# A change to a kernel

A Trainium2 kernel in Tile for eight cores. Each change is traced through the code before it is run; then its result is given, and at the end why.

## The inputs

From the reference program:

~~~python
kernel_name = 'mk_flamingo_gated_d1_seqx_r2_9a48d0'
~~~

The reference program's inputs, by name, type and shape, before any split over the cores:

~~~text
x: bfloat16 [16, 224, 512]
ctx_1024: bfloat16 [16, 750, 512]
g_xattn: bfloat16 [1]
g_ffn: bfloat16 [1]
L0_ffn_gate_w: bfloat16 [512, 8]
L0_ffn_w1: bfloat16 [8, 512, 256]
L0_ffn_w2: bfloat16 [8, 256, 512]
L0_ffn_w3: bfloat16 [8, 512, 256]
~~~

## The kernel

This version passes the check below.

~~~python
import numpy as np
import concourse.bass as bass
from concourse import mybir
from concourse.masks import make_identity
from concourse.libnrt import (
    PhysicalAddress,
    get_dma_mask_from_physical,
    logical_to_physical_core_id,
)
BF = mybir.dt.bfloat16
F32 = mybir.dt.float32
U32 = mybir.dt.uint32
AF = mybir.ActivationFunctionType
OP = mybir.AluOpType
EPS = 1e-5
TP = 112
NT = 4
D = 512
S = 750
SP = 125
SJ = 6
NE = 8
H = 256
def input_shard_spec():
    c = ("core_a", "core_b", "hbm")
    return {"x": (c, None, None), "ctx_1024": (c, None, None)}
def send_to_rank0(tc, cc, dst_of, src, sem):
    for arm in tc.SwitchCoreId([mybir.EngineType.Pool], n=256):
        rank = arm.logical % 8
        if rank == 0:
            cc.wait_entry_barrier(synchronizes=[dst_of(0)])
            cc.wait_inc(sem, 4 * 16 - 16 + 4 * 8, acquire=[dst_of(r) for r in range(8)])
            continue
        me = int(arm) % 128
        target = logical_to_physical_core_id(
            arm.logical - rank, arm.node_id_4, trn_type="TRN2"
        )
        pa = PhysicalAddress.from_phys(target, node_id=arm.node_id_4)
        cc.remote_dma(
            dst_of(rank),
            src,
            remote_sem=sem,
            pid=pa.pnc,
            routing_id=pa.rid,
            dma_engine_mask=get_dma_mask_from_physical(me, target),
        )
def layernorm_stats(nc, pool, x_ap, n):
    st = pool.tile([TP, 6], F32, name="bnst")
    mv = pool.tile([TP, 2], F32, name="bnmv")
    rs = pool.tile([TP, 1], F32, name="rstd")
    nc.vector.bn_stats(st[:], x_ap)
    nc.vector.bn_aggr(mv[:], st[:])
    return mv
def kernel(tc, ins, outs):
    nc = tc.nc
    x, ctx = ins["x"], ins["ctx_1024"]
    gx, gf, gw = ins["g_xattn"], ins["g_ffn"], ins["L0_ffn_gate_w"]
    w1, w2, w3 = ins["L0_ffn_w1"], ins["L0_ffn_w2"], ins["L0_ffn_w3"]
    out = outs[0]
    pid = nc.sync.partition_id()
    with (
        tc.sbuf_pool(name="big", bufs=1) as big,
        tc.sbuf_pool(name="work", bufs=3) as work,
        tc.sbuf_pool(name="small", bufs=4) as small,
    ):
        x_sb = big.tile([TP, 2, 2, D], BF, name="x_sb")
        ctx_sb = big.tile([SP, 2, SJ, D], BF, name="ctx_sb")
        w13_sb = big.tile([128, NE, 2, 4, H], BF, name="w13_sb")
        w2_sb = big.tile([128, NE, 2, D], BF, name="w2_sb")
        gw_sb = big.tile([128, 4, NE], BF, name="gw_sb")
        g_in = big.tile([128, 2], BF, name="g_in")
        tg = big.tile([128, 2], F32, name="tg")
        recv = big.tile([TP, NT, 8, D], BF, name="recv")
        x1 = big.tile([TP, NT, D], F32, name="x1")
        xnT = big.tile([128, 4, NT, TP], BF, name="xnT")
        ctxT = big.tile([128, 2, SJ, 4, SP], BF, name="ctxT")
        aT = big.tile([SP, 2, SJ, 2, TP], BF, name="aT")
        x2T = big.tile([128, NT, 4, TP], BF, name="x2T")
        scale = big.tile([TP, NT, NE], F32, name="scale")
        ident = big.tile([128, 128], BF, name="ident")
        eps_c = big.tile([128, 1], F32, name="eps_c")
        mhalf = big.tile([128, 1], F32, name="mhalf")
        for b in range(2):
            nc.sync.dma_start(out=x_sb[:, b], in_=x[b].rearrange("(p c) d -> p c d", c=2))
        for b in range(2):
            nc.sync.dma_start(
                out=ctx_sb[:, b], in_=ctx[b].rearrange("(p j) d -> p j d", j=SJ)
            )
        nc.scalar.dma_start(out=g_in[:, 0:1], in_=gx[:].to_broadcast((128, 1)))
        nc.scalar.dma_start(out=g_in[:, 1:2], in_=gf[:].to_broadcast((128, 1)))
        nc.scalar.dma_start(out=gw_sb[:], in_=gw[:, :].rearrange("(p c) e -> p c e", c=4))
        for e in range(NE):
            nc.sync.dma_start(out=w13_sb[:, e, 0], in_=w1[e].rearrange("(p c) h -> p c h", c=4))
            nc.sync.dma_start(out=w13_sb[:, e, 1], in_=w3[e].rearrange("(p c) h -> p c h", c=4))
            nc.sync.dma_start(out=w2_sb[:, e], in_=w2[e].rearrange("(p c) d -> p c d", c=2))
        make_identity(nc, ident[:])
        nc.vector.memset(eps_c[:], EPS)
        nc.vector.memset(mhalf[:], -0.5)
        nc.scalar.activation(tg[:], g_in[:], AF.Tanh)
        with tc.collective(
            replica_groups=[list(range(8))], shared_outs=[recv[:]], sems=NT
        ) as cc:
            with (
                tc.psum_pool(name="psT", bufs=2) as psT,
                tc.psum_pool(name="psH", bufs=2) as psH,
                tc.psum_pool(name="psY", bufs=2) as psY,
            ):
                def norm(dst, src):
                    st = small.tile([TP, 6], F32, name="st")
                    mv = small.tile([TP, 2], F32, name="mv")
                    ve = small.tile([TP, 1], F32, name="ve")
                    rs = small.tile([TP, 1], F32, name="rs")
                    nc.vector.bn_stats(st[:], src)
                    nc.vector.bn_aggr(mv[:], st[:])
                    nc.vector.tensor_scalar_add(ve[:], mv[:, 1:2], EPS)
                    nc.gpsimd.tensor_tensor(rs[:], ve[:], mhalf[:TP], OP.pow)
                    nc.vector.tensor_scalar(
                        dst, src, mv[:, 0:1], rs[:], OP.subtract, OP.mult
                    )
                for i in range(NT):
                    b, c = divmod(i, 2)
                    xn = work.tile([TP, D], BF, name="xn")
                    norm(xn[:], x_sb[:, b, c])
                    pt = psT.tile([128, 4, TP], BF, name="pt")
                    for k in range(4):
                        nc.tensor.transpose(pt[:, k], xn[:, k * 128 : (k + 1) * 128], ident[:TP, :TP])
                    nc.vector.tensor_copy(xnT[:, :, i], pt[:])
                for b in range(2):
                    for j in range(SJ):
                        pc = psT.tile([128, 4, 128], BF, name="pc")
                        for k in range(4):
                            nc.tensor.transpose(
                                pc[:, k, :SP], ctx_sb[:, b, j, k * 128 : (k + 1) * 128], ident[:SP, :SP]
                            )
                        if j % 2:
                            nc.vector.tensor_copy(ctxT[:, b, j], pc[:, :, :SP])
                        else:
                            nc.scalar.copy(ctxT[:, b, j], pc[:, :, :SP])
                    for j2 in range(SJ // 2):
                        ph = psH.tile([SP, 2, 2 * TP], F32, name="ph")
                        for jj in range(2):
                            for k in range(4):
                                nc.tensor.matmul(
                                    ph[:, jj],
                                    lhsT=ctxT[:, b, 2 * j2 + jj, k],
                                    rhs=xnT[:, k, 2 * b : 2 * b + 2],
                                    start=(k == 0),
                                    stop=(k == 3),
                                )
                        nc.scalar.activation(
                            aT[:, b, 2 * j2 : 2 * j2 + 2].rearrange("p j c t -> p (j c t)"),
                            ph[:].rearrange("p j t -> p (j t)"),
                            AF.Gelu_apprx_tanh,
                        )
                    for c in range(2):
                        i = 2 * b + c
                        py = psY.tile([TP, D], F32, name="py")
                        for j in range(SJ):
                            nc.tensor.matmul(
                                py[:],
                                lhsT=aT[:, b, j, c],
                                rhs=ctx_sb[:, b, j],
                                start=(j == 0),
                                stop=(j == SJ - 1),
                            )
                        nc.vector.scalar_tensor_tensor(
                            x1[:, i], py[:], tg[:TP, 0:1], x_sb[:, b, c], OP.mult, OP.add
                        )
                        x2 = work.tile([TP, D], BF, name="x2")
                        norm(x2[:], x1[:, i])
                        pt = psT.tile([128, 4, TP], BF, name="pt")
                        x2v = x2[:].rearrange("p (q c) -> p q c", c=4)
                        for k in range(4):
                            nc.tensor.transpose(pt[:, k], x2v[:, :, k], ident[:TP, :TP])
                        nc.vector.tensor_copy(x2T[:, i], pt[:])
                        pl = psY.tile([TP, NE], F32, name="py")
                        for k in range(4):
                            nc.tensor.matmul(
                                pl[:],
                                lhsT=x2T[:, i, k],
                                rhs=gw_sb[:, k],
                                start=(k == 0),
                                stop=(k == 3),
                            )
                        lg = small.tile([TP, NE], F32, name="lg")
                        mx = small.tile([TP, 8], F32, name="mx")
                        nm = small.tile([TP, 1], F32, name="nm")
                        ex = small.tile([TP, NE], F32, name="ex")
                        sm = small.tile([TP, 1], F32, name="sm")
                        rsm = small.tile([TP, 1], F32, name="rsm")
                        msk = small.tile([TP, NE], F32, name="msk")
                        nc.vector.tensor_copy(lg[:], pl[:])
                        nc.vector.max(mx[:], lg[:])
                        nc.vector.tensor_scalar_mul(nm[:], mx[:, 0:1], -1.0)
                        nc.scalar.activation(ex[:], lg[:], AF.Exp, bias=nm[:], accum_out=sm[:])
                        nc.vector.reciprocal(rsm[:], sm[:])
                        nc.vector.tensor_scalar(
                            msk[:], lg[:], mx[:, 1:2], rsm[:], OP.is_ge, OP.mult
                        )
                        nc.vector.tensor_mul(scale[:, i], ex[:], msk[:])
            with (
                tc.psum_pool(name="psF", bufs=2) as psF,
                tc.psum_pool(name="psG", bufs=2) as psG,
                tc.psum_pool(name="psO", bufs=2) as psO,
            ):
                for i in range(NT):
                    b, c = divmod(i, 2)
                    po = psO.tile([TP, D], F32, name="po")
                    for e in range(NE):
                        pf = psF.tile([TP, 2, H], F32, name="pf")
                        for k in range(4):
                            nc.tensor.matmul(
                                pf[:],
                                lhsT=x2T[:, i, k],
                                rhs=w13_sb[:, e, :, k],
                                start=(k == 0),
                                stop=(k == 3),
                            )
                        sl = work.tile([TP, H], BF, name="sl")
                        g = work.tile([TP, H], BF, name="g")
                        nc.scalar.activation(sl[:], pf[:, 0], AF.Silu, scale=scale[:, i, e : e + 1])
                        nc.vector.scalar_tensor_tensor(
                            g[:], pf[:, 1], scale[:, i, e : e + 1], sl[:], OP.mult, OP.mult
                        )
                        pg = psG.tile([128, 2, TP], BF, name="pg")
                        gv = g[:].rearrange("p (q c) -> p q c", c=2)
                        for k in range(2):
                            nc.tensor.transpose(pg[:, k], gv[:, :, k], ident[:TP, :TP])
                        gT = work.tile([128, 2, TP], BF, name="gT")
                        nc.vector.tensor_copy(gT[:], pg[:])
                        for k in range(2):
                            nc.tensor.matmul(
                                po[:],
                                lhsT=gT[:, k],
                                rhs=w2_sb[:, e, k],
                                start=(e == 0 and k == 0),
                                stop=(e == NE - 1 and k == 1),
                            )
                    o = work.tile([TP, D], BF, name="o")
                    nc.vector.scalar_tensor_tensor(
                        o[:], po[:], tg[:TP, 1:2], x1[:, i], OP.mult, OP.add
                    )
                    ov = out.rearrange("(r b) (p c) d -> b c p r d", b=2, c=2)
                    send_to_rank0(tc, cc, lambda r: recv[:, i, r], o[:], cc.sems[i])
                    nc.vector.tensor_copy(recv[:, i, 0], o[:])
                    nc.sync.dma_start(out=ov[b, c], in_=recv[:, i], cond=(pid == 0))
~~~

## The check

Each version is built for the chip and then run in the instruction-level simulator with its race detector on. The run must end, and the outputs must be finite and agree with the reference within bounds. A version can fail by a data race, a semaphore race, a deadlock, NaN or inf, wrong values, a read of memory that it has not written, or a refusal by the build. The simulator fills memory that was never written with NaN and refuses most reads of bytes that still belong to an earlier tile. Tile gives a tile its slot at its first write; tiles of one tag take their slots in the order in which the code first writes them, while other ready work may be reordered; a deadlock over slots is found when the kernel is built.

## Change 1, to the kernel above

~~~diff
--- before.py
+++ after.py
@@ -10,6 +10,10 @@
 BF = mybir.dt.bfloat16
 F32 = mybir.dt.float32
 U32 = mybir.dt.uint32
+U16 = mybir.dt.uint16
+I32 = mybir.dt.int32
+F16 = mybir.dt.float16
+AX = mybir.AxisListType
 AF = mybir.ActivationFunctionType
 OP = mybir.AluOpType
 EPS = 1e-5
@@ -21,6 +25,9 @@
 SJ = 6
 NE = 8
 H = 256
+CAP = 112
+HALF = 4 * CAP
+NIDX = 450
 def input_shard_spec():
     c = ("core_a", "core_b", "hbm")
     return {"x": (c, None, None), "ctx_1024": (c, None, None)}
@@ -44,13 +51,6 @@
             routing_id=pa.rid,
             dma_engine_mask=get_dma_mask_from_physical(me, target),
         )
-def layernorm_stats(nc, pool, x_ap, n):
-    st = pool.tile([TP, 6], F32, name="bnst")
-    mv = pool.tile([TP, 2], F32, name="bnmv")
-    rs = pool.tile([TP, 1], F32, name="rstd")
-    nc.vector.bn_stats(st[:], x_ap)
-    nc.vector.bn_aggr(mv[:], st[:])
-    return mv
 def kernel(tc, ins, outs):
     nc = tc.nc
     x, ctx = ins["x"], ins["ctx_1024"]
@@ -62,6 +62,10 @@
         tc.sbuf_pool(name="big", bufs=1) as big,
         tc.sbuf_pool(name="work", bufs=3) as work,
         tc.sbuf_pool(name="small", bufs=4) as small,
+        tc.psum_pool(name="psA", bufs=2) as psA,
+        tc.psum_pool(name="psB", bufs=2) as psB,
+        tc.psum_pool(name="psC", bufs=2) as psC,
+        tc.psum_pool(name="psD", bufs=2) as psD,
     ):
         x_sb = big.tile([TP, 2, 2, D], BF, name="x_sb")
         ctx_sb = big.tile([SP, 2, SJ, D], BF, name="ctx_sb")
@@ -72,175 +76,373 @@
         tg = big.tile([128, 2], F32, name="tg")
         recv = big.tile([TP, NT, 8, D], BF, name="recv")
         x1 = big.tile([TP, NT, D], F32, name="x1")
+        x2 = big.tile([TP, NT, D], BF, name="x2")
         xnT = big.tile([128, 4, NT, TP], BF, name="xnT")
         ctxT = big.tile([128, 2, SJ, 4, SP], BF, name="ctxT")
         aT = big.tile([SP, 2, SJ, 2, TP], BF, name="aT")
         x2T = big.tile([128, NT, 4, TP], BF, name="x2T")
         scale = big.tile([TP, NT, NE], F32, name="scale")
+        rank = big.tile([TP, NT, NE], F32, name="rank")
+        yT = [big.tile([128, 4, 2 * HALF + 1], BF, name=f"yT{b}") for b in range(2)]
+        idx = big.tile([128, 2, 2, 32], U16, name="idx")
+        flag = big.tile([1, 2], F32, name="flag")
+        flagi = big.tile([1, 1], I32, name="flagi")
         ident = big.tile([128, 128], BF, name="ident")
-        eps_c = big.tile([128, 1], F32, name="eps_c")
-        mhalf = big.tile([128, 1], F32, name="mhalf")
-        for b in range(2):
-            nc.sync.dma_start(out=x_sb[:, b], in_=x[b].rearrange("(p c) d -> p c d", c=2))
-        for b in range(2):
-            nc.sync.dma_start(
-                out=ctx_sb[:, b], in_=ctx[b].rearrange("(p j) d -> p j d", j=SJ)
-            )
+        mhalf = big.tile([128, 2], F32, name="mhalf")
+        ebase = big.tile([TP, 2, NE], F32, name="ebase")
+        iota8 = big.tile([TP, NE], F32, name="iota8")
+        iotac = big.tile([TP, CAP], BF, name="iotac")
+        ubase = big.tile([TP, 2, 4], F32, name="ubase")
+        upper = big.tile([TP, TP], BF, name="upper")
+        ones = big.tile([TP, TP], BF, name="ones")
+        wrapi = big.tile([TP, 8, 16], F32, name="wrapi")
+        wrapA = big.tile([TP, 128], F16, name="wrapA")
+        wrapB = big.tile([TP, 7], F32, name="wrapB")
+        nc.sync.dma_start(out=x_sb[:, 0], in_=x[0].rearrange("(p c) d -> p c d", c=2))
+        cv = [ctx[b].rearrange("(p j) d -> p j d", j=SJ) for b in range(2)]
+        nc.sync.dma_start(out=ctx_sb[:, 0, 0:2], in_=cv[0][:, 0:2])
+        nc.sync.dma_start(out=ctx_sb[:, 0, 2:6], in_=cv[0][:, 2:6])
+        nc.sync.dma_start(out=x_sb[:, 1], in_=x[1].rearrange("(p c) d -> p c d", c=2))
+        nc.sync.dma_start(out=ctx_sb[:, 1], in_=cv[1])
         nc.scalar.dma_start(out=g_in[:, 0:1], in_=gx[:].to_broadcast((128, 1)))
         nc.scalar.dma_start(out=g_in[:, 1:2], in_=gf[:].to_broadcast((128, 1)))
-        nc.scalar.dma_start(out=gw_sb[:], in_=gw[:, :].rearrange("(p c) e -> p c e", c=4))
+        nc.scalar.dma_start(out=gw_sb[:], in_=gw[:, :].rearrange("(c p) e -> p c e", c=4))
         for e in range(NE):
-            nc.sync.dma_start(out=w13_sb[:, e, 0], in_=w1[e].rearrange("(p c) h -> p c h", c=4))
-            nc.sync.dma_start(out=w13_sb[:, e, 1], in_=w3[e].rearrange("(p c) h -> p c h", c=4))
-            nc.sync.dma_start(out=w2_sb[:, e], in_=w2[e].rearrange("(p c) d -> p c d", c=2))
+            nc.sync.dma_start(out=w13_sb[:, e, 0], in_=w1[e].rearrange("(c p) h -> p c h", c=4))
+            nc.sync.dma_start(out=w13_sb[:, e, 1], in_=w3[e].rearrange("(c p) h -> p c h", c=4))
+            nc.sync.dma_start(out=w2_sb[:, e], in_=w2[e].rearrange("(c p) d -> p c d", c=2))
         make_identity(nc, ident[:])
-        nc.vector.memset(eps_c[:], EPS)
         nc.vector.memset(mhalf[:], -0.5)
+        nc.vector.memset(ebase[:], float(np.e))
         nc.scalar.activation(tg[:], g_in[:], AF.Tanh)
+        nc.vector.memset(ones[:], 1.0)
+        nc.gpsimd.affine_select(
+            out=upper[:], in_=ones[:], pattern=[[1, TP]], compare_op=OP.is_gt,
+            fill=0.0, base=0, channel_multiplier=-1,
+        )
+        imp = dict(allow_small_or_imprecise_dtypes=True)
+        nc.gpsimd.iota(iota8[:], pattern=[[1, NE]], base=0, channel_multiplier=0, **imp)
+        nc.gpsimd.iota(iotac[:], pattern=[[1, CAP]], base=0, channel_multiplier=0, **imp)
+        nc.gpsimd.iota(
+            ubase[:], pattern=[[HALF + 1, 2], [CAP, 4]], base=-HALF, channel_multiplier=0, **imp
+        )
+        nc.gpsimd.iota(wrapi[:], pattern=[[0, 8], [1, 16]], base=TP, channel_multiplier=-1, **imp)
+        nc.gpsimd.tensor_scalar(
+            wrapA[:], wrapi[:].rearrange("p a b -> p (a b)"), 16.0, 0.0, OP.mod, OP.is_equal
+        )
+        nc.vector.memset(wrapB[:], 1.0)
+        nc.gpsimd.affine_select(
+            out=wrapB[:], in_=wrapB[:], pattern=[[-16, 7]], compare_op=OP.is_ge,
+            fill=0.0, base=0, channel_multiplier=1,
+        )
+        nc.gpsimd.affine_select(
+            out=wrapB[:], in_=wrapB[:], pattern=[[16, 7]], compare_op=OP.is_ge,
+            fill=0.0, base=15, channel_multiplier=-1,
+        )
+        nc.vector.memset(idx[:], 0)
+        for b in range(2):
+            nc.vector.memset(yT[b][:, :, HALF : HALF + 1], 0.0)
+        def norm2(b, dst, src):
+            st = small.tile([TP, 2, 6], F32, name="st")
+            mv = small.tile([TP, 2, 2], F32, name="mv")
+            ve = small.tile([TP, 2], F32, name="ve")
+            rs = small.tile([TP, 2], F32, name="rs")
+            for c in range(2):
+                nc.vector.bn_stats(st[:, c], src(c))
+                nc.vector.bn_aggr(mv[:, c], st[:, c])
+            nc.vector.tensor_scalar_add(ve[:], mv[:, :, 1], EPS)
+            nc.gpsimd.tensor_tensor(rs[:], ve[:], mhalf[:TP], OP.pow)
+            for c in range(2):
+                nc.vector.tensor_scalar(
+                    dst(c), src(c), mv[:, c, 0:1], rs[:, c : c + 1], OP.subtract, OP.mult
+                )
+        def stage_a(b):
+            xn = work.tile([TP, 2, D], BF, name="xn")
+            norm2(b, lambda c: xn[:, c], lambda c: x_sb[:, b, c])
+            for c in range(2):
+                pt = psD.tile([128, 4, TP], BF, name="pd")
+                for k in range(4):
+                    nc.tensor.transpose(pt[:, k], xn[:, c, k * 128 : (k + 1) * 128], ident[:TP, :TP])
+                nc.vector.tensor_copy(xnT[:, :, 2 * b + c], pt[:])
+            for j in range(SJ):
+                pc = psA.tile([128, 4, 128], BF, name="pa")
+                for k in range(4):
+                    nc.tensor.transpose(
+                        pc[:, k, :SP], ctx_sb[:, b, j, k * 128 : (k + 1) * 128], ident[:SP, :SP]
+                    )
+                if j % 2:
+                    nc.vector.tensor_copy(ctxT[:, b, j], pc[:, :, :SP])
+                else:
+                    nc.scalar.copy(ctxT[:, b, j], pc[:, :, :SP])
+            for j2 in range(SJ // 2):
+                ph = psB.tile([SP, 2, 2 * TP], F32, name="pb")
+                for jj in range(2):
+                    for k in range(4):
+                        nc.tensor.matmul(
+                            ph[:, jj],
+                            lhsT=ctxT[:, b, 2 * j2 + jj, k],
+                            rhs=xnT[:, k, 2 * b : 2 * b + 2],
+                            start=(k == 0),
+                            stop=(k == 3),
+                        )
+                nc.scalar.activation(
+                    aT[:, b, 2 * j2 : 2 * j2 + 2].rearrange("p j c t -> p (j c t)"),
+                    ph[:].rearrange("p j t -> p (j t)"),
+                    AF.Gelu_apprx_tanh,
+                )
+            for c in range(2):
+                py = psC.tile([TP, D], F32, name="pc")
+                for j in range(SJ):
+                    nc.tensor.matmul(
+                        py[:],
+                        lhsT=aT[:, b, j, c],
+                        rhs=ctx_sb[:, b, j],
+                        start=(j == 0),
+                        stop=(j == SJ - 1),
+                    )
+                nc.vector.scalar_tensor_tensor(
+                    x1[:, 2 * b + c], py[:], tg[:TP, 0:1], x_sb[:, b, c], OP.mult, OP.add
+                )
+        def route(b):
+            t2 = slice(2 * b, 2 * b + 2)
+            norm2(b, lambda c: x2[:, 2 * b + c], lambda c: x1[:, 2 * b + c])
+            for c in range(2):
+                i = 2 * b + c
+                pt = psD.tile([128, 4, TP], BF, name="pd")
+                for k in range(4):
+                    nc.tensor.transpose(pt[:, k], x2[:, i, k * 128 : (k + 1) * 128], ident[:TP, :TP])
+                nc.vector.tensor_copy(x2T[:, i], pt[:])
+            pl = psD.tile([TP, 2, NE], F32, name="pd")
+            for c in range(2):
+                for k in range(4):
+                    nc.tensor.matmul(
+                        pl[:, c],
+                        lhsT=x2T[:, 2 * b + c, k],
+                        rhs=gw_sb[:, k],
+                        start=(k == 0),
+                        stop=(k == 3),
+                    )
+            lg = small.tile([TP, 2, NE], F32, name="lg")
+            mx = small.tile([TP, 2, 8], F32, name="mx")
+            ix = small.tile([TP, 2, 8], U32, name="ix")
+            ixf = small.tile([TP, 2, 2], F32, name="ixf")
+            zz = small.tile([TP, 2, NE], F32, name="zz")
+            ex = small.tile([TP, 2, NE], F32, name="ex")
+            sm = small.tile([TP, 2], F32, name="sm")
+            rsm = small.tile([TP, 2], F32, name="rsm")
+            oh = small.tile([TP, 2, 2, NE], F32, name="oh")
+            mask = small.tile([TP, 2, NE], BF, name="mask")
+            nc.vector.tensor_copy(lg[:], pl[:])
+            for c in range(2):
+                nc.vector.max(mx[:, c], lg[:, c])
+            nc.vector.tensor_tensor(
+                zz[:], lg[:], mx[:, :, 0:1].to_broadcast((TP, 2, NE)), OP.subtract
+            )
+            nc.gpsimd.tensor_tensor(ex[:], ebase[:], zz[:], OP.pow)
+            for c in range(2):
+                nc.vector.max_index(ix[:, c], mx[:, c], lg[:, c])
+            nc.vector.tensor_copy(ixf[:], ix[:, :, 0:2])
+            for c in range(2):
+                nc.vector.tensor_tensor(
+                    oh[:, c],
+                    iota8[:].unsqueeze(1).to_broadcast((TP, 2, NE)),
+                    ixf[:, c].unsqueeze(2).to_broadcast((TP, 2, NE)),
+                    OP.is_equal,
+                )
+            nc.vector.tensor_tensor(mask[:], oh[:, :, 0], oh[:, :, 1], OP.add)
+            pr = psD.tile([TP, 3, NE], F32, name="pd")
+            nc.tensor.matmul(pr[:, 0], lhsT=upper[:], rhs=mask[:, 0], start=True, stop=True)
+            nc.tensor.matmul(pr[:, 1], lhsT=upper[:], rhs=mask[:, 1], start=True, stop=False)
+            nc.tensor.matmul(pr[:, 1], lhsT=ones[:], rhs=mask[:, 0], start=False, stop=True)
+            nc.tensor.matmul(pr[:, 2], lhsT=ones[:], rhs=mask[:, 0], start=True, stop=False)
+            nc.tensor.matmul(pr[:, 2], lhsT=ones[:], rhs=mask[:, 1], start=False, stop=True)
+            nc.vector.tensor_reduce(sm[:], ex[:], AX.X, OP.add)
+            nc.vector.reciprocal(rsm[:], sm[:])
+            for c in range(2):
+                nc.vector.scalar_tensor_tensor(
+                    scale[:, 2 * b + c], ex[:, c], rsm[:, c : c + 1], mask[:, c], OP.mult, OP.mult
+                )
+            nc.vector.tensor_copy(rank[:, t2], pr[:, 0:2])
+            nc.vector.tensor_reduce(flag[:, b : b + 1], pr[0:1, 2], AX.X, OP.max)
+            u = small.tile([TP, 2, NE], F32, name="u")
+            q = small.tile([TP, 2, NE], F32, name="q")
+            w = small.tile([TP, 2, 2, NE], F32, name="w")
+            pos = small.tile([TP, 4], F32, name="pos")
+            bp = small.tile([TP, 4, 7], F16, name="bp")
+            nc.vector.tensor_tensor(
+                u[:],
+                rank[:, t2],
+                ubase[:].rearrange("p a b -> p (a b)").unsqueeze(1).to_broadcast((TP, 2, NE)),
+                OP.add,
+            )
+            nc.vector.scalar_tensor_tensor(
+                q[:], rank[:, t2], float(CAP), u[:], OP.is_lt, OP.mult
+            )
+            nc.vector.tensor_tensor(
+                w[:], oh[:], q[:].unsqueeze(2).to_broadcast((TP, 2, 2, NE)), OP.mult
+            )
+            nc.vector.tensor_reduce(
+                pos[:], w[:].rearrange("p a b e -> p (a b) e"), AX.X, OP.add
+            )
+            nc.vector.tensor_tensor(
+                bp[:],
+                wrapB[:].unsqueeze(1).to_broadcast((TP, 4, 7)),
+                pos[:].unsqueeze(2).to_broadcast((TP, 4, 7)),
+                OP.mult,
+            )
+            pi = psD.tile([128, 28], F32, name="pd")
+            nc.tensor.matmul(
+                pi[:], lhsT=wrapA[:], rhs=bp[:].rearrange("p a b -> p (a b)"), start=True, stop=True
+            )
+            nc.vector.tensor_scalar(idx[:, b, 0, 0:28], pi[:], 0.0, float(HALF), OP.min, OP.add)
+            nc.vector.tensor_scalar_max(idx[:, b, 1, 0:28], pi[:], 0.0)
+        def expert(b, e):
+            s = work.tile([TP, 2, CAP], BF, name="sel")
+            for c in range(2):
+                i = 2 * b + c
+                nc.vector.tensor_scalar(
+                    s[:, c], iotac[:], rank[:, i, e : e + 1], scale[:, i, e : e + 1],
+                    OP.is_equal, OP.mult,
+                )
+            pg = psA.tile([128, 4, CAP], F32, name="pa")
+            for k in range(4):
+                for c in range(2):
+                    nc.tensor.matmul(
+                        pg[:, k],
+                        lhsT=x2[:, 2 * b + c, k * 128 : (k + 1) * 128],
+                        rhs=s[:, c],
+                        start=(c == 0),
+                        stop=(c == 1),
+                    )
+            xs = work.tile([128, 4, CAP], BF, name="xs")
+            nc.scalar.copy(xs[:], pg[:])
+            ph = psB.tile([128, 2, 2, CAP], F32, name="pb")
+            for w in range(2):
+                for m in range(2):
+                    for k in range(4):
+                        nc.tensor.matmul(
+                            ph[:, w, m],
+                            lhsT=w13_sb[:, e, w, k, m * 128 : (m + 1) * 128],
+                            rhs=xs[:, k],
+                            start=(k == 0),
+                            stop=(k == 3),
+                        )
+            sl = work.tile([128, 2, CAP], BF, name="sl")
+            g = work.tile([128, 2, CAP], BF, name="g")
+            nc.scalar.activation(sl[:], ph[:, 0], AF.Silu)
+            nc.vector.tensor_tensor(g[:], ph[:, 1], sl[:], OP.mult)
+            py = psC.tile([128, 4, CAP], F32, name="pc")
+            for k in range(4):
+                for m in range(2):
+                    nc.tensor.matmul(
+                        py[:, k],
+                        lhsT=w2_sb[:, e, m, k * 128 : (k + 1) * 128],
+                        rhs=g[:, m],
+                        start=(m == 0),
+                        stop=(m == 1),
+                    )
+            o0 = e * CAP + (1 if e >= 4 else 0)
+            if e % 2:
+                nc.vector.tensor_copy(yT[b][:, :, o0 : o0 + CAP], py[:])
+            else:
+                nc.scalar.copy(yT[b][:, :, o0 : o0 + CAP], py[:])
+        def combine(b, h):
+            ga = work.tile([128, 4, NIDX, 1], BF, name="ga")
+            for k in range(4):
+                nc.gpsimd.indirect_copy(
+                    ga[:, k],
+                    yT[b][:, k, h * HALF : h * HALF + HALF + 1],
+                    idx[:, b, h, 0:29],
+                    i_know_this_is_slow=True,
+                )
+            for c in range(2):
+                i = 2 * b + c
+                po = psD.tile([TP, D], F32, name="pd")
+                for k in range(4):
+                    for r in range(2):
+                        n0 = (2 * c + r) * TP
+                        nc.tensor.matmul(
+                            po[:, k * 128 : (k + 1) * 128],
+                            lhsT=ga[:, k, n0 : n0 + TP, 0],
+                            rhs=ident[:],
+                            start=(r == 0),
+                            stop=(r == 1),
+                        )
+                if h == 0:
+                    nc.vector.scalar_tensor_tensor(
+                        x1[:, i], po[:], tg[:TP, 1:2], x1[:, i], OP.mult, OP.add
+                    )
+                else:
+                    o = work.tile([TP, D], BF, name="o")
+                    nc.vector.scalar_tensor_tensor(
+                        o[:], po[:], tg[:TP, 1:2], x1[:, i], OP.mult, OP.add
+                    )
+                    finish_tile(i, o)
+        def overflow_ffn(b):
+            so = small.tile([TP, 2, NE], F32, name="so")
+            t2 = slice(2 * b, 2 * b + 2)
+            nc.vector.scalar_tensor_tensor(
+                so[:], rank[:, t2], float(CAP), scale[:, t2], OP.is_ge, OP.mult
+            )
+            for c in range(2):
+                i = 2 * b + c
+                for e in range(NE):
+                    pf = psB.tile([TP, 2, H], F32, name="pb")
+                    for k in range(4):
+                        nc.tensor.matmul(
+                            pf[:],
+                            lhsT=x2T[:, i, k],
+                            rhs=w13_sb[:, e, :, k],
+                            start=(k == 0),
+                            stop=(k == 3),
+                        )
+                    sl = work.tile([TP, H], BF, name="osl")
+                    g = work.tile([TP, H], BF, name="og")
+                    nc.scalar.activation(sl[:], pf[:, 0], AF.Silu, scale=so[:, c, e : e + 1])
+                    nc.vector.scalar_tensor_tensor(
+                        g[:], pf[:, 1], so[:, c, e : e + 1], sl[:], OP.mult, OP.mult
+                    )
+                    pg = psA.tile([128, 2, TP], BF, name="pa")
+                    for k in range(2):
+                        nc.tensor.transpose(pg[:, k], g[:, k * 128 : (k + 1) * 128], ident[:TP, :TP])
+                    gT = work.tile([128, 2, TP], BF, name="ogT")
+                    nc.vector.tensor_copy(gT[:], pg[:])
+                    po = psC.tile([TP, D], F32, name="pc")
+                    for k in range(2):
+                        nc.tensor.matmul(
+                            po[:],
+                            lhsT=gT[:, k],
+                            rhs=w2_sb[:, e, k],
+                            start=(k == 0),
+                            stop=(k == 1),
+                        )
+                    nc.vector.scalar_tensor_tensor(
+                        x1[:, i], po[:], tg[:TP, 1:2], x1[:, i], OP.mult, OP.add
+                    )
+        stage_a(0)
+        route(0)
+        stage_a(1)
+        route(1)
+        nc.vector.tensor_reduce(flagi[:], flag[:], AX.X, OP.max)
+        for e in range(NE):
+            expert(0, e)
+        mx_n = nc.values_load(flagi[0:1, 0:1], min_val=0, max_val=2 * TP)
+        with tc.If(mx_n > CAP):
+            for b in range(2):
+                overflow_ffn(b)
         with tc.collective(
             replica_groups=[list(range(8))], shared_outs=[recv[:]], sems=NT
         ) as cc:
-            with (
-                tc.psum_pool(name="psT", bufs=2) as psT,
-                tc.psum_pool(name="psH", bufs=2) as psH,
-                tc.psum_pool(name="psY", bufs=2) as psY,
-            ):
-                def norm(dst, src):
-                    st = small.tile([TP, 6], F32, name="st")
-                    mv = small.tile([TP, 2], F32, name="mv")
-                    ve = small.tile([TP, 1], F32, name="ve")
-                    rs = small.tile([TP, 1], F32, name="rs")
-                    nc.vector.bn_stats(st[:], src)
-                    nc.vector.bn_aggr(mv[:], st[:])
-                    nc.vector.tensor_scalar_add(ve[:], mv[:, 1:2], EPS)
-                    nc.gpsimd.tensor_tensor(rs[:], ve[:], mhalf[:TP], OP.pow)
-                    nc.vector.tensor_scalar(
-                        dst, src, mv[:, 0:1], rs[:], OP.subtract, OP.mult
-                    )
-                for i in range(NT):
-                    b, c = divmod(i, 2)
-                    xn = work.tile([TP, D], BF, name="xn")
-                    norm(xn[:], x_sb[:, b, c])
-                    pt = psT.tile([128, 4, TP], BF, name="pt")
-                    for k in range(4):
-                        nc.tensor.transpose(pt[:, k], xn[:, k * 128 : (k + 1) * 128], ident[:TP, :TP])
-                    nc.vector.tensor_copy(xnT[:, :, i], pt[:])
-                for b in range(2):
-                    for j in range(SJ):
-                        pc = psT.tile([128, 4, 128], BF, name="pc")
-                        for k in range(4):
-                            nc.tensor.transpose(
-                                pc[:, k, :SP], ctx_sb[:, b, j, k * 128 : (k + 1) * 128], ident[:SP, :SP]
-                            )
-                        if j % 2:
-                            nc.vector.tensor_copy(ctxT[:, b, j], pc[:, :, :SP])
-                        else:
-                            nc.scalar.copy(ctxT[:, b, j], pc[:, :, :SP])
-                    for j2 in range(SJ // 2):
-                        ph = psH.tile([SP, 2, 2 * TP], F32, name="ph")
-                        for jj in range(2):
-                            for k in range(4):
-                                nc.tensor.matmul(
-                                    ph[:, jj],
-                                    lhsT=ctxT[:, b, 2 * j2 + jj, k],
-                                    rhs=xnT[:, k, 2 * b : 2 * b + 2],
-                                    start=(k == 0),
-                                    stop=(k == 3),
-                                )
-                        nc.scalar.activation(
-                            aT[:, b, 2 * j2 : 2 * j2 + 2].rearrange("p j c t -> p (j c t)"),
-                            ph[:].rearrange("p j t -> p (j t)"),
-                            AF.Gelu_apprx_tanh,
-                        )
-                    for c in range(2):
-                        i = 2 * b + c
-                        py = psY.tile([TP, D], F32, name="py")
-                        for j in range(SJ):
-                            nc.tensor.matmul(
-                                py[:],
-                                lhsT=aT[:, b, j, c],
-                                rhs=ctx_sb[:, b, j],
-                                start=(j == 0),
-                                stop=(j == SJ - 1),
-                            )
-                        nc.vector.scalar_tensor_tensor(
-                            x1[:, i], py[:], tg[:TP, 0:1], x_sb[:, b, c], OP.mult, OP.add
-                        )
-                        x2 = work.tile([TP, D], BF, name="x2")
-                        norm(x2[:], x1[:, i])
-                        pt = psT.tile([128, 4, TP], BF, name="pt")
-                        x2v = x2[:].rearrange("p (q c) -> p q c", c=4)
-                        for k in range(4):
-                            nc.tensor.transpose(pt[:, k], x2v[:, :, k], ident[:TP, :TP])
-                        nc.vector.tensor_copy(x2T[:, i], pt[:])
-                        pl = psY.tile([TP, NE], F32, name="py")
-                        for k in range(4):
-                            nc.tensor.matmul(
-                                pl[:],
-                                lhsT=x2T[:, i, k],
-                                rhs=gw_sb[:, k],
-                                start=(k == 0),
-                                stop=(k == 3),
-                            )
-                        lg = small.tile([TP, NE], F32, name="lg")
-                        mx = small.tile([TP, 8], F32, name="mx")
-                        nm = small.tile([TP, 1], F32, name="nm")
-                        ex = small.tile([TP, NE], F32, name="ex")
-                        sm = small.tile([TP, 1], F32, name="sm")
-                        rsm = small.tile([TP, 1], F32, name="rsm")
-                        msk = small.tile([TP, NE], F32, name="msk")
-                        nc.vector.tensor_copy(lg[:], pl[:])
-                        nc.vector.max(mx[:], lg[:])
-                        nc.vector.tensor_scalar_mul(nm[:], mx[:, 0:1], -1.0)
-                        nc.scalar.activation(ex[:], lg[:], AF.Exp, bias=nm[:], accum_out=sm[:])
-                        nc.vector.reciprocal(rsm[:], sm[:])
-                        nc.vector.tensor_scalar(
-                            msk[:], lg[:], mx[:, 1:2], rsm[:], OP.is_ge, OP.mult
-                        )
-                        nc.vector.tensor_mul(scale[:, i], ex[:], msk[:])
-            with (
-                tc.psum_pool(name="psF", bufs=2) as psF,
-                tc.psum_pool(name="psG", bufs=2) as psG,
-                tc.psum_pool(name="psO", bufs=2) as psO,
-            ):
-                for i in range(NT):
-                    b, c = divmod(i, 2)
-                    po = psO.tile([TP, D], F32, name="po")
-                    for e in range(NE):
-                        pf = psF.tile([TP, 2, H], F32, name="pf")
-                        for k in range(4):
-                            nc.tensor.matmul(
-                                pf[:],
-                                lhsT=x2T[:, i, k],
-                                rhs=w13_sb[:, e, :, k],
-                                start=(k == 0),
-                                stop=(k == 3),
-                            )
-                        sl = work.tile([TP, H], BF, name="sl")
-                        g = work.tile([TP, H], BF, name="g")
-                        nc.scalar.activation(sl[:], pf[:, 0], AF.Silu, scale=scale[:, i, e : e + 1])
-                        nc.vector.scalar_tensor_tensor(
-                            g[:], pf[:, 1], scale[:, i, e : e + 1], sl[:], OP.mult, OP.mult
-                        )
-                        pg = psG.tile([128, 2, TP], BF, name="pg")
-                        gv = g[:].rearrange("p (q c) -> p q c", c=2)
-                        for k in range(2):
-                            nc.tensor.transpose(pg[:, k], gv[:, :, k], ident[:TP, :TP])
-                        gT = work.tile([128, 2, TP], BF, name="gT")
-                        nc.vector.tensor_copy(gT[:], pg[:])
-                        for k in range(2):
-                            nc.tensor.matmul(
-                                po[:],
-                                lhsT=gT[:, k],
-                                rhs=w2_sb[:, e, k],
-                                start=(e == 0 and k == 0),
-                                stop=(e == NE - 1 and k == 1),
-                            )
-                    o = work.tile([TP, D], BF, name="o")
-                    nc.vector.scalar_tensor_tensor(
-                        o[:], po[:], tg[:TP, 1:2], x1[:, i], OP.mult, OP.add
-                    )
-                    ov = out.rearrange("(r b) (p c) d -> b c p r d", b=2, c=2)
-                    send_to_rank0(tc, cc, lambda r: recv[:, i, r], o[:], cc.sems[i])
-                    nc.vector.tensor_copy(recv[:, i, 0], o[:])
-                    nc.sync.dma_start(out=ov[b, c], in_=recv[:, i], cond=(pid == 0))
+            ov = out.rearrange("(r b) (p c) d -> b c p r d", b=2, c=2)
+            def finish_tile(i, o):
+                b, c = divmod(i, 2)
+                send_to_rank0(tc, cc, lambda r: recv[:, i, r], o[:], cc.sems[i])
+                nc.vector.tensor_copy(recv[:, i, 0], o[:])
+                nc.sync.dma_start(out=ov[b, c], in_=recv[:, i], cond=(pid == 0))
+            combine(0, 0)
+            combine(0, 1)
+            for e in range(NE):
+                expert(1, e)
+                if e == 3:
+                    combine(1, 0)
+            combine(1, 1)
~~~

### Trace

1. Hunks in diff order.
- Constants: U16, I32, F16 and AX are added, with CAP=112, HALF=448, NIDX=450. The uncalled `layernorm_stats` goes.
- Pools: psA to psD open for the whole kernel, two bufs each, tags pa/pb/pc/pd.
- Big tiles: x2, rank, yT[2], idx, flag, flagi, ebase, iota8, iotac, ubase, upper, ones, wrapi, wrapA and wrapB are new; eps_c goes.
- Loads: x and ctx are reordered, and gate, w1, w3, w2 change from `(p c)` to `(c p)`.
- Set-up: memsets, iotas and affine_selects.
- Bodies: stage_a, route, expert, combine, overflow_ffn; a runtime `tc.If`; the collective now opens after it.

2. Space. PSUM: the largest tiles are pa 4\*112\*4 = 1792 B, pb `[TP, 2, H]` F32 = 2048 B, pc 2048 B, pd `[TP, D]` F32 = 2048 B. Each is one bank; 4 pools × 2 = 8 banks, exactly the count. SBUF: big is about 152,000 B (w13 32768, recv 32768, w2 16384, yT 14352, ctx 12288, ctxT 12000, the rest smaller). Work is about 10.4 KB × 3, small about 1 KB × 4. The total of about 187 KB is below the usable 208 KiB. Closed.

3. Does the changed weight layout agree with its readers? Row k\*128+p now sits at `[p, e, w, k]`. `x2[:, i, k * 128 : (k + 1) * 128]` feeds both the x2T transposes and the gather, so partition p of block k is feature k\*128+p. For w2, hidden row m\*128+p meets `g[:, m]`, whose lhsT columns were `m * 128 : (m + 1) * 128`. The overflow path transposes `g[:, k * 128 : ...]` likewise. The removed strided views `x2v` and `gv` matched the old layout. Closed.

4. Routing. `ebase ** zz` is e^(lg-max), with zz ≤ 0, so it is finite. max gives 8 values from 8 logits; max_index gives their positions; oh[c, r] is one-hot for the two best; mask is their sum. scale = ex·rsm·mask equals the old product in the absence of ties.
`upper` keeps 1 where j-p > 0, so `lhsT=upper` gives output j the sum over p<j: an exclusive rank. Tile c=1 adds `ones` times mask 0. In bank pr, does a later `start=True` destroy an open group? The order is pr0 (whole), pr1 start/add, pr2 start/add; each group is finished before the next start, and the Trainium skill (PSUM) says start clears bits, not data. Closed.

5. Positions. ubase: e=0 → -448, e=3 → -112, e=4 → -448+449 = 1, e=7 → 337. For e<4 pos = rank+112e-448, between -448 and -1; for e≥4 it is 1 to 448; with overflow q=0.
Half 0 index is min(pos,0)+448: e=3, rank 111 → 447; e≥4 or overflow → 448. Half 1 is max(pos,0): e=4, rank 0 → 1; e=7, rank 111 → 448; otherwise 0. The half 1 slice starts at column 448, so 1 is column 449, and expert 4 writes `o0 = 4*112+1 = 449`. Column 448 is the zero column, memset in set-up. Both slices have 449 columns, so index 448 is the last. Closed with no access out of bounds.

6. Wrapping of indices. wrapA[p, m] is 1 where (112-p+m%16) mod 16 is 0, so p%16 = m%16; the operand of mod is never negative, since p ≤ 111. wrapB[p, q] keeps 0 ≤ p-16q ≤ 15. Then pi[m, 7a+q] = pos[16q+m%16, a], one term per sum. Magnitudes to 448 are exact in F16. Index n = 112a+p is on row n%16, column n//16 = 7a+p//16, repeated for every 16-partition group. Does a count of 450 read unwritten indices? 448 and 449 fall in column 28, rows 0 and 1; `idx[..., 0:29]` is covered by `nc.vector.memset(idx[:], 0)`. They point to written columns and their outputs are not read. Whether the builder demands some other count for indirect_copy the Trainium skill does not say.

7. Expert. `iotac == rank` times scale yields one nonzero at most per token; 0..111 is exact in bf16. An unselected token has scale 0, so its equal rank adds nothing. Scaling x2 before w1 and w3 gives silu(s·h1)·(s·h3), as before, with one more bf16 rounding. Every slot is written: empty ones hold 0, so no NaN. pg, ph and py finish each group before the next start in the bank.

8. Combine. ga rows (2c+r)\*112..+112 match a=2c+r from pos's `(a b)`. Matmul with ident turns [128, 112] into [112, 128]; r=0,1 accumulate. combine(1,0) comes after e==3: columns 0..448 of yT[1] come from experts 0..3 and the memset. expert(1,4) onward writes from 449, disjoint in each k row. combine(0,·) follows all expert(0,·). Could h=1 lose h=0? x1[i] is updated in place at h=0 and read at h=1, a tracked dependency. Closed.

9. Operands per engine. GpSimd touches only SBUF: pow, iota, select, indirect_copy. VectorE takes one PSUM input at most: `g` uses ph and sl, x1 uses po and x1. `w` has a broadcast with three free dims, which fits the 3-D tensor patterns that the Trainium skill (DVE operands) gives for the two-tensor op. `pr[0:1, 2]` starts on partition 0. wrapA and bp are both F16. flagi is an int32 output of a max, not an added sum.

10. Slots. pd is taken in order: pt, pt, then pt, pt, pl, pr, pi per route, then po. Does any pd tile wait for a later one? pl is freed by the copy to lg, pr by the rank copy and flag reduce, pi by two idx writes; none waits on a later pd tile. pa feeds pb feeds pc within an expert, each drained to SBUF. ga has three slots, and each is freed by the po matmuls. No cycle.

11. The branch. flag[0:1, b] is written by both routes before `flagi`; counts are at most 224, equal to max_val. `max_n > CAP` holds exactly when some rank ≥ 112 exists. The If body adds only overflow parts to x1, with `so` zero elsewhere; x1 is read afterwards by combine. A skipped body leaves no unwritten tile for a later reader: so, osl, og and ogT are read only inside. Closed.

12. Collective. `finish_tile` is bound before `combine(0, 0)`. Tiles go 0, 1 in combine(0,1), then 2, 3 in combine(1,1), each once with its own `cc.sems[i]`; the wait is 4\*16-16+4\*8 = 80, unchanged along with the send. recv has no earlier access. The local copy to recv[:, i, 0] and the DMA keep their order. No removed wait.

13. Forecast. Nothing found fails. The riskiest new access is the indirect_copy with computed U16 indices, closed by the clamps `OP.min, OP.add` and `tensor_scalar_max` together with the zero column. What remains is an unseen builder rule on indirect_copy or values_load, or the tolerance on one extra bf16 rounding. A pass is expected.

Verdict before the run: it passes the check (chance of passing: 78 in 100).

### Result

The version was refused by the build.

~~~text
AssertionError: tensor_scalar on nc.gpsimd: op0=mod and op1=is_equal must each be one of bypass, add, subtract, mult, max, min, is_equal, is_gt, is_ge, is_le, is_lt, the Pool engine's TENSOR_SCALAR op set (neuron-cc: NCC_IXCG966 "Instruction engine check failed (Pool)"; a bit-vector op pair is a Vector-engine-only form there, NCC_IBIR766). not_equal and the bit-vector ops run on nc.vector.tensor_scalar; divide, pow, mod and abs_max on neither engine's tensor_scalar
~~~

## Trying a fix

The message rejects a `tensor_scalar` on `nc.gpsimd` whose op0 is mod and whose op1 is is_equal. Mod is outside the printed Pool set and, by the last clause, runs on neither engine's tensor_scalar, so moving the line to VectorE does not help. Change 1 added one such call, the one that fills `wrapA`; step 6 follows its arithmetic but does not ask whether Pool has the op. The other printed uses of `tensor_scalar` name no divide, pow, mod or abs_max. The two Pool `pow` calls are `tensor_tensor`. A repair must supply wrapA[p, m] = 1 where p%16 = m%16, without mod. `ident` already holds this: its columns 0 to 111 are 7 blocks of 16, and row p has its single one at column 16q+s, with s = p%16. Summing over q gives the 16 residues, repeated 8 times.

~~~diff
--- before.py
+++ after.py
@@ -96,5 +96,5 @@
         upper = big.tile([TP, TP], BF, name="upper")
         ones = big.tile([TP, TP], BF, name="ones")
-        wrapi = big.tile([TP, 8, 16], F32, name="wrapi")
+        wrapi = big.tile([TP, 16], F32, name="wrapi")
         wrapA = big.tile([TP, 128], F16, name="wrapA")
         wrapB = big.tile([TP, 7], F32, name="wrapB")
@@ -127,7 +127,10 @@
             ubase[:], pattern=[[HALF + 1, 2], [CAP, 4]], base=-HALF, channel_multiplier=0, **imp
         )
-        nc.gpsimd.iota(wrapi[:], pattern=[[0, 8], [1, 16]], base=TP, channel_multiplier=-1, **imp)
-        nc.gpsimd.tensor_scalar(
-            wrapA[:], wrapi[:].rearrange("p a b -> p (a b)"), 16.0, 0.0, OP.mod, OP.is_equal
+        nc.vector.tensor_reduce(
+            wrapi[:], ident[:TP, :TP].rearrange("p (q s) -> p s q", s=16), AX.X, OP.add
+        )
+        nc.vector.tensor_copy(
+            wrapA[:].rearrange("p (a s) -> p a s", s=16),
+            wrapi[:].unsqueeze(1).to_broadcast((TP, 8, 16)),
         )
         nc.vector.memset(wrapB[:], 1.0)
~~~

The sum reads 7 terms for each of 16 residues, at most one of them 1, so `wrapi` and the F16 copy in `wrapA` are exact. All 128 columns are written, and `ident` is filled before the read. `wrapi` shrinks from 512 to 64 bytes per partition. The new risk is the permuted view, which keeps two free dimensions. The refusal stopped the build early, so later calls are untested: `indirect_copy` with 450 outputs and `values_load` weigh most. Chance of passing: 62 in 100.

The patched version passed the check.

The run confirms that the cause was right, that the rebuilt `wrapA` and every later line build, and that the outputs agree with the reference; the patched version was not run on a chip. The patch cures the fault, since the refused operation is gone and the matrix is the same. It gives up only the fill of `wrapA` on GpSimd, which now runs on VectorE and waits for `ident`. Both hunks were tested together.

## Why change 1 failed

The op set of the instruction on its engine decides the case, and it comes from the message: in a GpSimd tensor_scalar both ALU ops must belong to the Pool set, which has no remainder. The assertion fires while the line is traced, before any data exists, so the sound values of the matrix could not save it. Before the change the printed kernel wrote out no GpSimd tensor_scalar, and its VectorE ones used subtract with mult, and is_ge with mult.

On a chip. The build refuses this version, so no program exists and nothing reaches a chip.

The trace in hindsight. Step 9 claimed to check operands per engine, yet says only "GpSimd touches only SBUF: pow, iota, select, indirect_copy". That list omits the added `nc.gpsimd.tensor_scalar`. Step 6 worked out the values and the sign of the mod operand and took the op itself to be legal. Step 13 did allow for an unseen builder rule, but looked for it in indirect_copy or values_load, so its forecast of a pass was wrong; the patched version passed with both of those unchanged. The passing kernel's only GpSimd arithmetic written out in its code is `tensor_tensor` with `OP.pow`, a different instruction, which settles nothing for this one. Listing each new engine, instruction and ALU op together would have isolated the line; the op set that refuses it is given by the message. Smaller slips, none of them the cause: step 11 writes `max_n` where the code has `mx_n`, and its "some rank ≥ 112 exists" holds only for selected tokens, since an unselected token after exactly 112 selected ones also has rank 112. Steps 7 and 13 count one extra bf16 rounding, but the scale in `s`, the gathered `xs` and the expert outputs in `yT` are each rounded to BF; the patched version agrees with the reference within bounds all the same.

To carry over. When a change adds a tensor_scalar, check each ALU op against the op set of that instruction on that engine, not only its memory and value range; `pow` accepted in a GpSimd tensor_tensor says nothing about `mod` in a GpSimd tensor_scalar.
